# A change to a kernel

A Trainium2 kernel in raw Bass. Each change is traced through the code before it is run; then its result is given, and at the end why.

## The inputs

From the reference program:

~~~python
kernel_name = 'mk_macaron_d2_jaxref_r8_58c84e'
~~~

The reference program's inputs, by name, type and shape:

~~~text
L0_attn_x: float32 [32, 256, 128]
L0_attn_W_qkv: float32 [384, 128]
L0_attn_b_qkv: float32 [384]
L0_ffn_router_w: float32 [128, 8]
L0_ffn_w1: float32 [8, 128, 512]
L0_ffn_b1: float32 [8, 512]
L0_ffn_w2: float32 [8, 512, 128]
L0_ffn_b2: float32 [8, 128]
L0_ffn_gamma: float32 [8, 128]
L0_ffn_beta: float32 [8, 128]
L1_attn_w_q: float32 [128, 1024]
L1_attn_w_k: float32 [128, 1024]
L1_attn_w_v: float32 [128, 1024]
L1_attn_w_o: float32 [1024, 128]
L1_attn_rel_bias_table: float32 [32, 16]
L1_ffn_w_gate: float32 [352, 128]
L1_ffn_w_up: float32 [352, 128]
L1_ffn_w_down: float32 [128, 352]
~~~

## The kernel

This version passes the check below. Parts that the changes do not touch are left out, as marked.

~~~python
# ... lines 1 to 4 stand in the diff
F32 = mybir.dt.float32
F16 = mybir.dt.float16
I32 = mybir.dt.int32
U32 = mybir.dt.uint32
ALU = mybir.AluOpType
ACT = mybir.ActivationFunctionType
AX = mybir.AxisListType
P = 128
D = 128
SEQ = 256
BATCH = 32
TOKENS = BATCH * SEQ
TILES = TOKENS // P
GT = 4
GROUPS = TILES // GT
GN = GT * P
SEQ_TILES = SEQ // P
GROUP_SEQS = GN // SEQ
ALPHA = 0.99
RSQRT_MAGIC = float(0x5F3759DF)
NEWTON_STEPS = 3
class Memory:
    def __init__(self, nc, stack, prefix, clears=True):
        self.nc, self.stack, self.prefix = nc, stack, prefix
        self.sems = []
        if clears:
            stack.callback(self.clear)
    def clear(self):
        numbers = sorted(sem.num for sem in self.sems)
        firsts = [n for n in numbers if n - 1 not in numbers]
        lasts = [n for n in numbers if n + 1 not in numbers]
        if numbers:
            with self.nc.Block() as block:
                @block.sync
                def _(sp):
                    for first, last in zip(firsts, lasts):
                        sp.sem_clear(range(first, last + 1))
    def sb(self, name, shape, dtype=F32):
        return self.stack.enter_context(self.nc.sbuf_tensor(self.prefix + name, shape, dtype))
    def ps(self, name, shape, dtype=F32):
        return self.stack.enter_context(self.nc.psum_tensor(self.prefix + name, shape, dtype))
    def sem(self, name):
        self.sems.append(self.stack.enter_context(self.nc.semaphore(self.prefix + name)))
        return self.sems[-1]
class Chain:
    def __init__(self, eng, sem):
        self.eng, self.sem, self.n = eng, sem, 0
    def restart(self):
        self.eng.sem_clear(self.sem)
        self.n = 0
    def link(self, ins):
# ... lines 56 to 110 left out
def loop_groups(eng, first, last, body):
    if last > first:
        with eng.Fori(first, last) as i:
# ... lines 114 to 122 left out
def decay_attention(nc, name, x_res, ident, wqkv_dram, bqk_dram, bv_dram, decay_dram, combine):
    with ExitStack() as stack:
# ... lines 125 to 142 left out
        v_ps = m.ps("v_ps", [P, GT, D])
# ... lines 144 to 150 left out
        q_done, k_done, v_done = m.sem("q_done"), m.sem("k_done"), m.sem("v_done")
# ... lines 152 to 165 left out
        def _(v):
# ... lines 167 to 175 left out
            def values(i):
                v.wait_ge(v_done, i + 1)
                v.tensor_tensor(val[:], v_ps[:], bv[:].unsqueeze(1).to_broadcast([P, GT, D]), ALU.add).then_inc(v_ready, 1)
# ... lines 179 to 190 left out
            v.sem_inc(o_free, 1)
# ... lines 192 to 198 left out
        def _(act):
# ... lines 200 to 215 left out
            def body(i):
                if there(i, 1):
                    act.wait_ge(s_done, (i + 1) * GROUP_SEQS)
                    projections(i + 1)
                    act.wait_ge(v_done, i + 2)
# ... lines 221 to 236 left out
            act.wait_ge(v_done, 1)
# ... lines 238 to 241 left out
        def _(pe):
# ... lines 243 to 249 left out
            def project(i):
                pe.wait_ge(zT_ready, i + 1)
                pe.matmul(q_ps[:], wqkv[:, 0:D], zT[:], start=True, stop=True).then_inc(q_done, 1)
                pe.matmul(k_ps[:], wqkv[:, D:2 * D], zT[:], start=True, stop=True).then_inc(k_done, 1)
                if there(i, -1):
                    pe.wait_ge(v_ready, i)
                for r in range(GT):
                    ins = pe.matmul(v_ps[:, r, :], zT[:, r * P:(r + 1) * P], wqkv[:, 2 * D:3 * D], start=True, stop=True)
                ins.then_inc(v_done, 1)
            def scores(i):
                pe.wait_ge(q_ready, i + 1)
                pe.wait_ge(k_ready, i + 1)
                for b in range(GROUP_SEQS):
                    c = b * SEQ
                    pe.matmul(s_ps[b][:, 0:SEQ], kT[:, c:c + P], qT[:, c:c + SEQ], start=True, stop=True)
                    pe.matmul(s_ps[b][:, SEQ:SEQ + P], kT[:, c + P:c + SEQ], qT[:, c + P:c + SEQ],
                              start=True, stop=True).then_inc(s_done, 1)
            def outputs(i):
                pe.wait_ge(v_ready, i + 1)
                pe.wait_ge(o_free, i + 1)
                for b in range(GROUP_SEQS):
                    pe.wait_ge(s_ready, i * GROUP_SEQS + (b + 1))
                    t = b * SEQ_TILES
                    pe.matmul(o_ps[:, t, :], sT[:, b, 0:P], val[:, t, :], start=True, stop=True)
                    pe.matmul(o_ps[:, t + 1, :], sT[:, b, P:2 * P], val[:, t, :], start=True, stop=False)
                    ins = pe.matmul(o_ps[:, t + 1, :], sT[:, b, 2 * P:3 * P], val[:, t + 1, :], start=False, stop=True)
                ins.then_inc(o_done, 1)
            def body(i):
                scores(i)
                if there(i, 1):
                    project(i + 1)
                if there(i, 2):
                    turn(i + 2)
                outputs(i)
            pe.wait_ge(loaded, 64)
            turn(0)
            project(0)
# ... lines 287 to 300 left out
SET = 2
SET_TILES = SET * BLOCK_TILES
SETS = -(-(TOKENS * TOP_K // BLOCK_ROWS + EXPERTS - 1) // (2 * SET)) * 2
# ... lines 304 to 308 left out
RING = 4
# ... lines 310 to 330 left out
def route_tokens(nc, name, x_res, ident, a, w, dram_rows, scattered, stream):
    with ExitStack() as stack:
# ... lines 333 to 339 left out
        before = m.sb("before", [P, P], F16)
# ... lines 341 to 380 left out
        carried = m.sem("carried")
# ... lines 382 to 385 left out
        def step_pairs(eng, pair, behind_first=None):
            pair(0)
            if behind_first:
                behind_first()
            loop_groups(eng, 1, STEPS // 2 - 1, pair)
            pair(STEPS // 2 - 1)
# ... lines 392 to 422 left out
        def _(v):
# ... lines 424 to 461 left out
            def pair(j):
# ... lines 463 to 505 left out
            step_pairs(v, pair, keep_low_w1)
# ... lines 507 to 512 left out
        def _(act):
# ... lines 514 to 528 left out
            def pair(j):
# ... lines 530 to 540 left out
            step_pairs(act, pair, keep_high_w1)
# ... lines 542 to 544 left out
        def _(pe):
# ... lines 546 to 566 left out
            def pair(j):
# ... lines 568 to 574 left out
            step_pairs(pe, pair)
        @block.gpsimd
        def _(pool):
            def pair(j):
                for s in range(2):
                    pool.wait_ge(target_ready, j * 2 + (s + 1))
                    pool.sem_inc(carried, 1)
                    pool.wait_ge(z_doubled, j * 2 + (s + 1))
                    pool.sem_inc(carried, 1)
# ... lines 584 to 588 left out
            step_pairs(pool, pair)
            pool.wait_ge(scattered[0], STEPS // 2 * SCATTERS)
            pool.wait_ge(scattered[1], STEPS // 2 * SCATTERS)
def run_experts(nc, name, ident, w, dram_rows, dram_results, returned):
    with ExitStack() as stack:
        m = Memory(nc, stack, name)
        z = [m.sb(f"z{b}", [P, SET_TILES, ROW]) for b in range(RING)]
        slot = [m.sb(f"slot{b}", [P, SET_TILES], U32) for b in range(RING)]
# ... lines 597 to 614 left out
        slot_ready, zb_ready, result_ready = m.sem("slot_ready"), m.sem("zb_ready"), m.sem("result_ready")
        carried = m.sem("carried")
# ... lines 617 to 630 left out
        def load_values(table, kind, highest):
            _, values = nc.values_load_multi_w_load_instructions(
                table, engines=[kind], min_val=0, max_val=highest,
                skip_runtime_bounds_check_because="counted up from zero in whole blocks and clamped where the table is made")
# ... lines 635 to 643 left out
        def _(sp):
# ... lines 645 to 657 left out
            def ring(j):
                for q in range(RING):
                    n = j * RING + q
                    if behind(j, q, 3):
                        if not early(n, 1):
                            sp.wait_ge(z_turned, n * SET)
                            sp.sem_inc(carried, 1)
                            sp.wait_ge(zb_ready, n)
                            sp.sem_inc(carried, 1)
                            sp.wait_ge(slot_ready, n)
                            sp.sem_inc(carried, 1)
                        load_rows(n + 3, (q + 3) % RING)
                        load_b2(n + 3, (q + 3) % RING)
                    if behind(j, q, 1):
                        if not early(n, 3):
                            sp.wait_ge(result_ready, n - 2)
                            sp.sem_inc(carried, 1)
# ... lines 675 to 681 left out
        def _(pe):
# ... lines 683 to 716 left out
            pair = experts(mybir.EngineType.PE, 1, 2)
# ... lines 718 to 720 left out
            for n in range(SETS):
                following, pair = pair[:SET], pair[SET:]
                for b in range(SET):
# ... lines 724 to 728 left out
                    if b == 0 and not pair and n + 2 < SETS:
                        pair = experts(mybir.EngineType.PE, n + 2, min(2, SETS - n - 2))
                now = following
        @block.scalar
        def _(act):
# ... lines 734 to 745 left out
            def pair(j):
# ... lines 747 to 763 left out
            pair(0)
            loop_groups(act, 1, SETS // 2 - 1, pair)
            pair(SETS // 2 - 1)
        @block.vector
        def _(v):
# ... lines 769 to 785 left out
            def roots(first, last):
                at = slice(first * SET_TILES, last * SET_TILES)
# ... lines 788 to 828 left out
        def _(pool):
            def add_b2(n, nth, q):
                pool.wait_ge(z_loaded[q], nth * SET_LOADS + SET_LOADS)
                pool.sem_inc(carried, 1)
                pool.wait_ge(b2_loaded[q], nth * SET_LOADS + SET_LOADS)
                pool.sem_inc(carried, 1)
                if not early(n, RING):
                    pool.wait_ge(o_free, n - (RING - 1))
                    pool.sem_inc(carried, 1)
# ... lines 838 to 841 left out
            def take_slots(n, nth, q):
                if not early(n, RING):
                    pool.wait_ge(returned[q % 2], (nth * (RING // 2) + q // 2 - 1) * SET_RETURNS)
                    pool.sem_inc(carried, 1)
                pool.tensor_copy(slot[q][:], z[q][:, :, D:ROW].bitcast(U32).rearrange("p t o -> p (t o)")).then_inc(slot_ready, 1)
            def give_back(n, q):
                pool.wait_ge(result_ready, n + 1)
                pool.sem_inc(carried, 1)
                pool.wait_ge(slot_ready, n + 1)
                pool.sem_inc(carried, 1)
                for t in range(SET_TILES):
                    pool.indirect_dma_start(dram_results, bass.IndirectOffsetOnAxis(ap=slot[q][:, t:t + 1], axis=0),
# ... lines 854 to 870 left out
class Combine:
# ... lines 872 to 876 left out
    def allocate(self, m, groups):
# ... lines 878 to 881 left out
        self.carried = m.sem("carried")
    def load(self, sp, i, first):
        for h in range(self.HALVES):
            if not (isinstance(i, int) and i == 0):
                sp.wait_ge(self.landed[h], i * 16)
                sp.sem_inc(self.carried, 1)
            if h == 0 and first > 0:
                sp.wait_ge(self.added, i - (first - 1))
                sp.sem_inc(self.carried, 1)
# ... lines 891 to 916 left out
    def add_second(self, eng, i, first=0):
        eng.wait_ge(self.weighted, i + 1)
        eng.sem_inc(self.carried, 1)
# ... lines 920 to 923 left out
    def add(self, v, i, first=0):
# ... lines 925 to 927 left out
        v.sem_inc(self.carried, 1)
# ... lines 929 to 940 left out
class Fp4:
# ... lines 942 to 953 left out
    def peaks(self, v, src):
        return v.tensor_reduce(self.peak[:], self.blocked(src), AX.X, ALU.max, apply_absolute_value=True)
# ... lines 956 to 959 left out
    def scales(self, v, chain, src):
        chain.link(self.peaks(v, src))
        return self.scales_of_peaks(v, chain)
    def divide(self, eng, src):
        return eng.tensor_tensor(self.blocked(self.ratio[:]), self.blocked(src), self.per_block(self.inverse[:]), ALU.mult)
# ... lines 965 to 977 left out
class Fp4Stream:
# ... lines 979 to 989 left out
    def peaks(self, v, src):
        return v.tensor_reduce(self.peak, self.blocked(src), AX.X, ALU.max, apply_absolute_value=True)
# ... lines 992 to 999 left out
    def divide(self, eng, src, part=0, parts=1):
        at, size, blocks = self.width // parts * part, self.width // parts, self.blocks // parts
        inverse = self.inverse[:, part * blocks:(part + 1) * blocks]
        return eng.tensor_tensor(self.blocked(self.ratio[:, at:at + size]), self.blocked(src[:, at:at + size]),
# ... lines 1004 to 1063 left out
def fp4_ffn(nc, name, x_res, ident, w_up_gate, w_down, ln, raw_there, out_dram, attention):
    with ExitStack() as stack:
# ... lines 1066 to 1093 left out
        stored, carried = m.sem("stored"), m.sem("carried")
# ... lines 1095 to 1098 left out
        def _(sp):
            def store(i):
                sp.wait_ge(o_free, i + 2)
                sp.sem_inc(carried, 1)
# ... lines 1103 to 1109 left out
        def _(v):
# ... lines 1111 to 1166 left out
            v.sem_inc(o_free, 1)
# ... lines 1168 to 1239 left out
        def _(act):
# ... lines 1241 to 1311 left out
            last = GROUPS - 1
            finish(GROUPS)
            h_turn(last - 1, 1)
            h_size(last, 2)
            h_size(last, 3)
            h_turn(last - 1, 2)
            h_turn(last - 1, 3)
            for r in range(GT):
                h_turn(last, r)
        @block.tensor
        def _(pe):
# ... lines 1323 to 1331 left out
            def project(ps, done, half, n):
                for q in range(PAIR):
                    r = half * PAIR + q
                    ins = pe.matmul(ps[:, q, 0:INNER], zqT[:, r * P:(r + 1) * P], w_up_gate[:, n * INNER:(n + 1) * INNER],
                                    start=True, stop=True)
                ins.then_inc(done, 1)
            def project_gate(i, half):
# ... lines 1339 to 1341 left out
                project(gate_ps, gate_done, half, 0)
            def project_up(i, half):
                if there(i, -1) or half > 0:
                    pe.wait_ge(h_ready, i * HALVES + half)
                project(up_ps, up_done, half, 1)
# ... lines 1347 to 1368 left out
            def body(i):
                ahead, behind = there(i, 1), there(i, -1)
                if ahead:
# ... lines 1372 to 1376 left out
                if ahead:
# ... lines 1378 to 1381 left out
                if ahead:
# ... lines 1383 to 1395 left out
            last = GROUPS - 1
            h_turn(last, 0)
            for r in range(GT):
                if r + 1 < GT:
                    h_turn(last, r + 1)
                down(last, r)
HEADS = 16
D_HEAD = 64
# ... lines 1404 to 1406 left out
QUAD = 4
QUADS = HEADS // QUAD
PROBS = 8
SCORES = 4
TURNS = 16
NEGS = 4
OUTPUT_LAG = 9
# ... lines 1414 to 1417 left out
QUAD_PAIRS = QUAD // 2
Q, K, V = range(3)
# ... lines 1420 to 1423 left out
FIRST_BANK = ((Q, 0), (V, 0), (Q, 1), None)
SECOND_BANK = ((K, 0), None, (K, 1), (V, 1))
UNITS = GROUP_SEQS * QUAD
GROUP_UNITS = QUADS * UNITS
# ... lines 1428 to 1430 left out
DISTANCES = 2 * SEQ
class PositionBias:
    def __init__(self, nc, m, bias, a):
        self.bias, self.a = bias, a
        self.vec_dram = nc.dram_tensor("bias_by_distance", (HEADS, DISTANCES), F32, kind="Internal").ap()
# ... lines 1436 to 1438 left out
        self.reversed = m.sb("reversed", [P, SEQ_TILES, HEADS, SEQ])
# ... lines 1440 to 1448 left out
    def skew(self, sp):
        sp.wait_ge(self.written, 16)
        for t in range(SEQ_TILES):
            src = bass.AP(self.vec_dram.tensor, t * P, [[1, P], [DISTANCES, HEADS], [1, SEQ]])
            sp.dma_start(self.reversed[:, t, :, :], src).then_inc(self.skewed, 16)
# ... lines 1454 to 1459 left out
    def turn_round(self, act):
        act.wait_ge(self.skewed, 16 * SEQ_TILES)
        for t in range(SEQ_TILES):
            act.activation(self.bias[:, t, :, :], self.reversed[:, t, :, ::-1], ACT.Copy).then_inc(self.bias_ready, 1)
        act.wait_ge(self.bias_ready, SEQ_TILES)
# ... lines 1465 to 1467 left out
def combine_and_prepare(nc, name, x_res, ident, bias, w_up_gate, w_down, norms, combine, a):
    with ExitStack() as stack:
# ... lines 1470 to 1485 left out
        def _(act):
# ... lines 1487 to 1490 left out
            def weigh_groups(first, last):
                loop_groups(act, first, last, lambda i: combine.weigh_second(act, i))
# ... lines 1493 to 1528 left out
    LOADS = 16 * 4
    def __init__(self, m, a):
        self.a = a
        self.wqk = m.sb("wqk", [P, 2, HEADS // 2, D])
        self.wv = m.sb("wv", [P, HEADS * D_HEAD])
        self.wo = m.sb("wo", [P, HEADS // 2, D])
        self.loaded = m.sem("attention_loaded")
    def load(self, sp):
        sp.dma_start(self.wqk[:, Q], self.a["wq"]).then_inc(self.loaded, 16)
        sp.dma_start(self.wqk[:, K], self.a["wk"]).then_inc(self.loaded, 16)
        sp.dma_start(self.wv[:], self.a["wv"]).then_inc(self.loaded, 16)
        sp.dma_start(self.wo[:], self.a["wo"]).then_inc(self.loaded, 16)
    def wait(self, eng):
        eng.wait_ge(self.loaded, self.LOADS)
def bias_attention(nc, name, x_res, ident, bias, norms, weights, raw_done):
    with ExitStack() as stack:
        m = Memory(nc, stack, name)
        wqk, wv, wo = weights.wqk, weights.wv, weights.wo
        wqk_high = m.sb("wqk_high", [P, 2, HEADS // 2, D], F16)
        wqk_low = m.sb("wqk_low", [P, 2, HEADS // 2, D], F16)
        wv_high = m.sb("wv_high", [P, HEADS * D_HEAD], F16)
        wv_low = m.sb("wv_low", [P, HEADS * D_HEAD], F16)
        z = m.sb("z", [P, GT, D])
        shift = m.sb("shift", [P, TILES])
        zT = m.sb("zT", [P, 2, GN], F16)
        keyT = m.sb("keyT", [P, 2, GN], F16)
        qkT = [m.sb(f"qkT{b}", [P, 2, QUAD_PAIRS, GN]) for b in range(2)]
        val = [m.sb(f"val{b}", [P, 2, GT, QUAD * D_HEAD], F16) for b in range(2)]
        neg = [m.sb(f"neg{b}", [P, SEQ_TILES, SEQ]) for b in range(NEGS)]
        neg_max = [m.sb(f"neg_max{b}", [P, SEQ_TILES]) for b in range(NEGS)]
        prob = [m.sb(f"prob{b}", [P, SEQ_TILES, SEQ]) for b in range(PROBS)]
        total = [m.sb(f"total{b}", [P, SEQ_TILES]) for b in range(PROBS)]
        inverse = [m.sb(f"inverse{b}", [P, SEQ_TILES]) for b in range(PROBS)]
        parts = [m.sb(f"parts{b}", [P, 2, SEQ_TILES, SEQ], F16) for b in range(PROBS)]
        probT = [m.sb(f"probT{b}", [P, 2, SEQ_TILES, SEQ_TILES, P], F16) for b in range(TURNS)]
        scaled_inverse = [m.sb(f"scaled_inverse{b}", [P, SEQ_TILES]) for b in range(PROBS)]
        ctxT = [m.sb(f"ctxT{b}", [P, SEQ]) for b in range(CONTEXTS)]
        s_ps = [m.ps(f"s_ps{b}", [P, SEQ_TILES, SEQ]) for b in range(SCORES)]
        ctx_ps = m.ps("ctx_ps", [P, SEQ])
        o_ps = m.ps("o_ps", [P, GT, D])
        act_ps = m.ps("act_ps", [P, 512])
        v_ps = m.ps("v_ps", [P, 512])
        link = m.sem("link")
        stats_ready, z_ready, act_done, act_taken = m.sem("stats_ready"), m.sem("z_ready"), m.sem("act_done"), m.sem("act_taken")
        v_done, v_high, v_taken = m.sem("v_done"), m.sem("v_high"), m.sem("v_taken")
        s_done = [m.sem(f"s_done{h}") for h in range(2)]
        max_ready, part_high = m.sem("max_ready"), [m.sem(f"part_high{h}") for h in range(2)]
        part_low = [m.sem(f"part_low{h}") for h in range(2)]
        turned = [m.sem(f"turned{b}") for b in range(TURNS)]
        o_read, normalised, taken = m.sem("o_read"), m.sem("normalised"), m.sem("taken")
        exp_ready, inverse_ready = m.sem("exp_ready"), m.sem("inverse_ready")
# ... lines 1580 to 1586 stand in the diff
        PER_QUAD = len(FIRST_SLOTS)
        FIRST_LEAD, FIRST_USES = 1 + QUAD_PAIRS, QUADS * PER_QUAD + 1
        SECOND_LEAD, SECOND_USES = QUAD_PAIRS, QUADS * PER_QUAD
        Z_QUAD, Z_UNIT = 2, 2 * UNITS + 5
        VALUE_DOWN = VALUE_SCALE / (Z_SCALE * A_SCALE)
        OUT_SCALE = 1.0 / (PROB_SCALE * VALUE_SCALE)
        HIGH, LOW = range(2)
        SEQ_PAIRS = QUADS * QUAD_PAIRS
        def value(g, part, seq):
            return val[g % 2][:, part, seq * SEQ_TILES:(seq + 1) * SEQ_TILES, :].rearrange("p t d -> p (t d)")
        def last_group(i):
            return isinstance(i, int) and i == GROUPS - 1
        def first_group(i):
            return isinstance(i, int) and i == 0
        def unmade(i, g, n):
            return sum(slot <= n for slot in PAIR_SLOTS) if last_group(i) and g == QUADS - 1 else 0
        def behind_z(i, g):
            return 1 if g > Z_QUAD and not last_group(i) else 0
        def first_made(i, g, n):
            return i * FIRST_USES + (FIRST_LEAD + g * PER_QUAD + FIRST_SLOTS.index(n) + 1 + behind_z(i, g) - unmade(i, g, n))
        def second_made(i, g, n):
            return i * SECOND_USES + (SECOND_LEAD + g * PER_QUAD + SECOND_SLOTS.index(n) + 1 - unmade(i, g, n))
        def z_number(i):
            return 1 if first_group(i) else (i - 1) * FIRST_USES + (FIRST_LEAD + (Z_QUAD + 1) * PER_QUAD + 1)
        def first_number(i, g, n):
            if n == FIRST_VALUE:
                return first_made(i, g, n)
            if g > 0:
                return first_made(i, g - 1, n)
            return 2 + PAIR_SLOTS.index(n) if first_group(i) else first_made(i - 1, QUADS - 1, n)
        def second_number(i, g, n):
            if n == SECOND_VALUE:
                return second_made(i, g, n)
            if g > 0:
                return second_made(i, g - 1, n)
            return 1 + PAIR_SLOTS.index(n) if first_group(i) else second_made(i - 1, QUADS - 1, n)
        def high_number(i, g):
            return i * (QUADS + 1) + (1 + g + 1 + behind_z(i, g))
        def high_z_number(i):
            return 1 if first_group(i) else (i - 1) * (QUADS + 1) + (1 + Z_QUAD + 1 + 1)
        def pair_number(i, k):
            return i * (GROUP_UNITS // 2) + (k // 2 + 1)
        def quad_of(k):
            return k // UNITS
        def unit_behind(i, k, n):
            return (i, k + n) if k + n < GROUP_UNITS else (i + 1, k + n - GROUP_UNITS)
        def unit_before(i, k, n):
            if k >= n:
                return (i, k - n)
            return None if first_group(i) else (i - 1, k - n + GROUP_UNITS)
        def split_by(k):
            return SPLIT_BY[k % SPLIT_ROUND]
        def split_use(i, k):
            per_round = SPLIT_BY.count(split_by(k))
            rounds = GROUP_UNITS // SPLIT_ROUND
            return i * (rounds * per_round) + (k // SPLIT_ROUND * per_round + SPLIT_BY[:k % SPLIT_ROUND + 1].count(split_by(k)))
        def turn_use(i, k):
            return i * (GROUP_UNITS // TURNS) + (k // TURNS + 1)
        def follows(i, g):
            return (i, g + 1) if g + 1 < QUADS else (i + 1, 0)
        def early(i, k, n):
            return isinstance(i, int) and i * GROUP_UNITS + k < n
        def projection(i, g, n):
            return (*(follows(i, g) if n in PAIR_SLOTS else (i, g)), n)
        def has_slot(g, j, ahead):
            if (SECOND_BANK if j % 2 else FIRST_BANK)[j // 2] is None:
                return False
            return j // 2 not in PAIR_SLOTS or g + 1 < QUADS or ahead
        def slot_at(i, k, ahead):
            if k < GROUP_UNITS:
                return (i, quad_of(k), k % UNITS) if has_slot(quad_of(k), k % UNITS, ahead) else None
            return (i + 1, 0, 0) if ahead else None
        @block.sync
        def _(sp):
            def keep_keys(i):
                if first_group(i):
                    sp.wait_ge(s_done[0], pair_number(i, 0))
                else:
                    sp.wait_ge(v_done, second_number(i - 1, QUADS - 1, SECOND_VALUE))
                    sp.sem_inc(carried, 1)
                sp.dma_start(keyT[:], zT[:]).then_inc(key_ready, 16)
            def turn_parts(i, k):
                sp.wait_ge(part_low[split_by(k)], split_use(i, k))
                sp.sem_inc(carried, 1)
                if not early(i, k, TURNS):
                    sp.wait_ge(o_read, i * (GROUP_UNITS // 2) + ((k - TURNS) // 2 + 1))
                    sp.sem_inc(carried, 1)
                sp.dma_start_transpose(probT[k % TURNS][:].rearrange("p a t c q -> p (a t c) q"),
                                       parts[k % PROBS][:].rearrange("p a t n -> p (a t n)")).then_inc(turned[k % TURNS], 16)
            def group(i):
                keep_keys(i)
                for k in range(GROUP_UNITS):
# ... lines 1679 to 1682 left out
        def _(v):
            chain = Chain(v, link)
            def statistics_behind(i):
                v.wait_ge(o_added, i + 1)
                v.sem_inc(max_begun, 1)
                norms.raw(v, i * GT, GT, x_res)
            def biased_max(i, k):
                h = quad_of(k) * QUAD + k % QUAD
                v.wait_ge(s_done[k % 2], pair_number(i, k))
                if not early(i, k, NEGS):
                    v.wait_ge(exp_ready, i * GROUP_UNITS + (k - NEGS + 1))
                v.sem_inc(max_begun, 1)
                for t in range(SEQ_TILES):
                    ins = v.tensor_tensor_reduce(neg[k % NEGS][:, t, :], s_ps[k % SCORES][:, t, :], bias[:, t, h, :], -1.0, HUGE,
                                                 ALU.add, ALU.min, neg_max[k % NEGS][:, t:t + 1])
                ins.then_inc(max_ready, 1)
            def invert(i, k):
                v.wait_ge(exp_ready, i * GROUP_UNITS + (k + 1))
                v.reciprocal(inverse[k % PROBS][:], total[k % PROBS][:]).then_inc(inverse_ready, 1)
            def low_part(i, k):
                v.wait_ge(part_high[BY_VECTOR], split_use(i, k))
                for t in range(SEQ_TILES):
                    ins = v.scalar_tensor_tensor(parts[k % PROBS][:, LOW, t, :], prob[k % PROBS][:, t, :],
                                                 scaled_inverse[k % PROBS][:, t:t + 1], parts[k % PROBS][:, HIGH, t, :], ALU.mult, ALU.subtract)
                ins.then_inc(part_low[BY_VECTOR], 1)
            def keep_low_second(i, g):
                v.wait_ge(v_high, i * QUADS + (g + 1))
                v.scalar_tensor_tensor(value(g, LOW, 1), v_ps[:], VALUE_DOWN, value(g, HIGH, 1), ALU.mult, ALU.subtract).then_inc(v_taken, 1)
            def keep_low_z(i):
                v.wait_ge(high_ready, high_z_number(i))
                v.scalar_tensor_tensor(zT[:, 1, :], act_ps[:], Z_SCALE, zT[:, 0, :], ALU.mult, ALU.subtract)\
                    .then_inc(act_taken, 1)
            def take_queries(i, g, n):
                v.wait_ge(act_done, first_number(i, g, n))
                v.tensor_scalar(qkT[g % 2][:, Q, FIRST_BANK[n][1], :], act_ps[:], 1.0 / (Z_SCALE * A_SCALE), None, ALU.mult)\
                    .then_inc(act_taken, 1)
            def keep_low_first(i, g):
                v.wait_ge(high_ready, high_number(i, g))
                v.scalar_tensor_tensor(value(g, LOW, 0), act_ps[:], VALUE_DOWN, value(g, HIGH, 0), ALU.mult, ALU.subtract)\
                    .then_inc(act_taken, 1)
            def add_output(i):
                v.wait_ge(mixed, pair_number(i, GROUP_UNITS - 2))
                xs = x_res[:, bass.ds(i * GT, GT), :]
                v.tensor_tensor(xs, o_ps[:], xs, ALU.add).then_inc(o_added, 1)
            def body(i, first, ahead):
                for k in range(GROUP_UNITS):
                    g, j = quad_of(k), k % UNITS
                    if k + 3 < GROUP_UNITS or ahead:
                        biased_max(*unit_behind(i, k, 3))
# ... lines 1732 to 1735 left out
                    elif j % 2 == 0 and has_slot(g, j, ahead):
                        take_queries(*projection(i, g, j // 2))
                    if k == Z_UNIT + 1 and ahead:
# ... lines 1739 to 1741 left out
                    if k + 1 < GROUP_UNITS or ahead:
                        invert(*unit_behind(i, k, 1))
                    if k == OUTPUT_LAG + 1 and not first:
                        add_output(i - 1)
                    if k == OUTPUT_LAG + 2 and not first:
# ... lines 1747 to 1752 left out
            for of in (Q, K):
                v.wait_ge(qk_high, of + 1)
                v.scalar_tensor_tensor(wqk_low[:, of], wqk[:, of], A_SCALE, wqk_high[:, of], ALU.mult, ALU.subtract).then_inc(qk_low, 1)
# ... lines 1756 to 1759 left out
            v.scalar_tensor_tensor(wv_low[:], wv[:], A_SCALE, wv_high[:], ALU.mult, ALU.subtract).then_inc(wv_ready, 1)
# ... lines 1761 to 1767 left out
            last = GROUPS - 1
            add_output(last)
            statistics_behind(last)
        @block.scalar
        def _(act):
# ... lines 1773 to 1777 left out
            def high_part(i, k):
                act.wait_ge(normalised, split_use(i, k))
                if not early(i, k, PROBS):
                    act.wait_ge(turned[(k - PROBS) % TURNS], 16 * turn_use(*unit_before(i, k, PROBS)))
                act.activation(parts[k % PROBS][:, HIGH, :, :], prob[k % PROBS][:], ACT.Copy).then_inc(part_high[BY_POOL], 1)
            def exponent(i, k):
                act.wait_ge(max_ready, i * GROUP_UNITS + (k + 1))
                if not early(i, k, PROBS):
                    act.wait_ge(part_low[split_by(k)], split_use(i, k) - SPLIT_BY.count(split_by(k)))
                for t in range(SEQ_TILES):
# ... lines 1788 to 1790 left out
            def take_high_z(i):
                act.wait_ge(act_done, z_number(i))
                act.activation(zT[:, 0, :], act_ps[:], ACT.Copy, scale=Z_SCALE).then_inc(high_ready, 1)
            def take_high_first(i, g):
                act.wait_ge(act_done, first_number(i, g, FIRST_VALUE))
                act.activation(value(g, HIGH, 0), act_ps[:], ACT.Copy, scale=VALUE_DOWN).then_inc(high_ready, 1)
            def take_high_second(i, g):
                act.wait_ge(v_done, second_number(i, g, SECOND_VALUE))
                act.activation(value(g, HIGH, 1), v_ps[:], ACT.Copy, scale=VALUE_DOWN).then_inc(v_high, 1)
            def take_keys(i, g, n):
                act.wait_ge(v_done, second_number(i, g, n))
                act.activation(qkT[g % 2][:, K, SECOND_BANK[n][1], :], v_ps[:], ACT.Copy, scale=1.0 / (Z_SCALE * A_SCALE)).then_inc(v_taken, 1)
# ... lines 1803 to 1807 left out
            def body(i, first, ahead):
                for k in range(GROUP_UNITS):
                    g, j = quad_of(k), k % UNITS
# ... lines 1811 to 1814 left out
                    elif j % 2 and has_slot(g, j, ahead):
                        take_keys(*projection(i, g, j // 2))
                    if j % 2 == 0 and unit_before(i, k, OUTPUT_LAG + 1):
                        keep_context(*unit_before(i, k, OUTPUT_LAG + 1))
                    if k == Z_UNIT + 1 and ahead:
                        take_high_z(i + 1)
                    if k + 2 < GROUP_UNITS or ahead:
                        exponent(*unit_behind(i, k, 2))
                    before = unit_before(i, k, 2)
                    if before and split_by(before[1]) == BY_POOL:
                        high_part(*before)
                    if k == Z_UNIT - 5 and ahead:
# ... lines 1827 to 1829 left out
            for of in (Q, K):
                act.activation(wqk_high[:, of], wqk[:, of], ACT.Copy, scale=A_SCALE).then_inc(qk_high, 1)
# ... lines 1832 to 1834 left out
            act.activation(wv_high[:], wv[:], ACT.Copy, scale=A_SCALE).then_inc(wv_half, 1)
# ... lines 1836 to 1838 left out
            exponent(0, 1)
            body(0, True, True)
            for i in range(1, GROUPS - 1):
                body(i, False, True)
            body(GROUPS - 1, False, False)
            last = GROUPS - 1
            for k in range(GROUP_UNITS - 2, GROUP_UNITS):
                if split_by(k) == BY_POOL:
                    high_part(last, k)
            for k in range(GROUP_UNITS - OUTPUT_LAG - 1, GROUP_UNITS, 2):
                keep_context(last, k)
        @block.gpsimd
        def _(pool):
            def high_part(i, k):
                pool.wait_ge(inverse_ready, i * GROUP_UNITS + (k + 1))
                if not early(i, k, PROBS):
                    pool.wait_ge(turned[(k - PROBS) % TURNS], 16 * turn_use(*unit_before(i, k, PROBS)))
                pool.sem_inc(taken, 1)
                pool.tensor_scalar(scaled_inverse[k % PROBS][:], inverse[k % PROBS][:], PROB_SCALE, None, ALU.mult)
                for t in range(SEQ_TILES):
                    ins = pool.tensor_scalar(parts[k % PROBS][:, HIGH, t, :], prob[k % PROBS][:, t, :], inverse[k % PROBS][:, t:t + 1],
                                             PROB_SCALE, ALU.mult, ALU.mult)
                ins.then_inc(part_high[BY_VECTOR], 1)
            def normalise(i, k):
                pool.wait_ge(inverse_ready, i * GROUP_UNITS + (k + 1))
                pool.sem_inc(taken, 1)
                for t in range(SEQ_TILES):
                    ins = pool.tensor_scalar(prob[k % PROBS][:, t, :], prob[k % PROBS][:, t, :], inverse[k % PROBS][:, t:t + 1],
                                             PROB_SCALE, ALU.mult, ALU.mult)
                ins.then_inc(normalised, 1)
            def low_part(i, k):
                pool.wait_ge(part_high[BY_POOL], split_use(i, k))
                pool.tensor_tensor(parts[k % PROBS][:, LOW, :, :], prob[k % PROBS][:], parts[k % PROBS][:, HIGH, :, :], ALU.subtract)\
                    .then_inc(part_low[BY_POOL], 1)
            def body(i, ahead):
                for k in range(1, GROUP_UNITS, 2):
                    (high_part if split_by(k) == BY_VECTOR else normalise)(i, k)
                    if k + 1 < GROUP_UNITS or ahead:
                        behind = unit_behind(i, k, 1)
                        (high_part if split_by(behind[1]) == BY_VECTOR else normalise)(*behind)
                    for n in (3, 2):
                        before = unit_before(i, k, n)
                        if before and split_by(before[1]) == BY_POOL:
                            low_part(*before)
            high_part(0, 0)
            body(0, True)
            loop_groups(pool, 1, GROUPS - 1, lambda i: body(i, True))
            body(GROUPS - 1, False)
            for k in range(GROUP_UNITS - 2, GROUP_UNITS):
                if split_by(k) == BY_POOL:
# ... lines 1889 to 1906 stand in the diff
                    wide = QUAD * D_HEAD
# ... lines 1908 to 1949 stand in the diff
                    pe.wait_ge(v_taken, second_number(i, g, SECOND_VALUE))
                if not early(i, k, 2):
# ... lines 1952 to 2006 stand in the diff
class Stream:
    def __init__(self, m, x_res, ident, x_dram, ident_dram):
        self.x_res, self.ident, self.x_dram, self.ident_dram = x_res, ident, x_dram, ident_dram
        self.ident_in = m.sem("ident_in")
        self.x_in = [m.sem(f"x_in{n}") for n in range(STREAM_PARTS)]
    def load_part(self, eng, n):
        per = TILES // STREAM_PARTS
        eng.dma_start(self.x_res[:, n * per:(n + 1) * per, :], self.x_dram[:, n * per:(n + 1) * per, :]).then_inc(self.x_in[n], 16)
    def load_ident(self, eng):
        eng.dma_start(self.ident[:], self.ident_dram).then_inc(self.ident_in, 16)
    def wait_part(self, eng, n):
        eng.wait_ge(self.x_in[n], 16)
    def wait_ident(self, eng):
        eng.wait_ge(self.ident_in, 16)
def build(nc, a, out):
    x_dram = a["x"].rearrange("(t p) d -> p t d", p=P)
    out_dram = out.rearrange("(t p) d -> p t d", p=P)
    with ExitStack() as stack:
        m = Memory(nc, stack, "top_", clears=False)
        x_res = m.sb("x_res", [P, TILES, D])
        ident = m.sb("ident", [P, P])
        stream = Stream(m, x_res, ident, x_dram, a["ident"])
        w_up_gate = m.sb("w_up_gate", [P, 2 * INNER])
        w_down = m.sb("w_down", [P, CHUNK_COUNT, P])
        bias = m.sb("bias", [P, SEQ_TILES, HEADS, SEQ])
        norms = LayerNorm(m, TILES, 1e-5)
        dram_rows, dram_results = sparse_buffers(nc)
        routes = {"gate": m.sb("gate", [P, TOP_K, TILES])}
        combine, raw_there = None, False
        for n, phase in enumerate(PHASES):
            if phase[0] == "A" and phase[1] == "0":
                decay_attention(nc, f"p{n}_", x_res, ident, a["wqkv"], a["bqk"], a["bv"], a["decay"], combine)
            if phase[0] == "M":
                left = moe(nc, f"p{n}_", x_res, ident, a, dram_rows, dram_results, routes, m, stream if n == 0 else None)
            if phase[0] == "C":
                combine_and_prepare(nc, f"p{n}_", x_res, ident, bias, w_up_gate, w_down, norms, combine, a)
                raw_there = combine is not None
            if phase[0] == "F":
                next_weights = AttentionWeights(m, a) if PHASES[n + 1:n + 2] == ("A1",) else None
                fp4_ffn(nc, f"p{n}_", x_res, ident, w_up_gate, w_down, norms, raw_there, out_dram if n == len(PHASES) - 1 else None,
                        next_weights)
                raw_there = False
            if phase == "A1":
                bias_attention(nc, f"p{n}_", x_res, ident, bias, norms, next_weights, sum(RAW_BESIDE_END))
                raw_there = True
            combine = left if phase[0] == "M" else None
def shape_constants():
    k = np.arange(P)[:, None]
    q = np.arange(SEQ)[None, :]
    def decayed(dist):
# ... lines 2057 to 2096 left out
def kernel(**inputs):
    import concourse.bacc as bacc
    from concourse.bass_utils import run_bass_kernel_spmd
# ... lines 2100 to 2108 left out
~~~

## The check

Each version is built for the chip and then run in the instruction-level simulator with its race detector on. The run must end, and the outputs must be finite and agree with the reference within bounds. A version can fail by a data race, a semaphore race, a deadlock, NaN or inf, wrong values, a read of memory that it has not written, or a refusal by the build. The simulator fills memory that was never written with NaN and refuses most reads of bytes that still belong to an earlier tile.

## Change 1, to the kernel above

~~~diff
--- before.py
+++ after.py
@@ -1,4 +1,5 @@
 from contextlib import ExitStack
+from functools import partial
 import numpy as np
 import concourse.bass as bass
 import concourse.mybir as mybir
@@ -1580,7 +1581,7 @@
         ctx_kept, mixed, o_added = m.sem("ctx_kept"), m.sem("mixed"), m.sem("o_added")
         qk_high, qk_low = m.sem("qk_high"), m.sem("qk_low")
         wv_half, wv_ready = m.sem("wv_half"), m.sem("wv_ready")
-        carried = m.sem("carried")
+        carried, told = m.sem("carried"), m.sem("told")
         high_ready, key_ready = m.sem("high_ready"), m.sem("key_ready")
         max_begun = m.sem("max_begun")
         block = stack.enter_context(nc.Block())
@@ -1889,18 +1890,26 @@
                     low_part(GROUPS - 1, k)
         @block.tensor
         def _(pe):
-            def turn_z(i):
+            def turn_z_ready(i):
                 pe.wait_ge(z_ready, i + 1)
                 if not first_group(i):
                     pe.wait_ge(act_taken, z_number(i) - 1)
+            def turn_z(i, next_ready=None):
                 for r in range(GT):
+                    if r == GT - 1:
+                        tell(next_ready)
                     ins = pe.transpose(act_ps[:, r * P:(r + 1) * P], z[:, r, :], ident[:])
                 ins.then_inc(act_done, 1)
-            def three_passes(out, lhsT, rhs, start=True, stop=True):
-                pe.matmul(out, lhsT[0], rhs[0], start=start, stop=False)
+            def tell(next_ready):
+                if next_ready:
+                    next_ready()
+                    pe.sem_inc(told, 1)
+            def three_passes(out, lhsT, rhs, next_ready=None):
+                pe.matmul(out, lhsT[0], rhs[0], start=True, stop=False)
                 pe.matmul(out, lhsT[0], rhs[1], start=False, stop=False)
-                return pe.matmul(out, lhsT[1], rhs[0], start=False, stop=stop)
-            def project(out, g, use):
+                tell(next_ready)
+                return pe.matmul(out, lhsT[1], rhs[0], start=False, stop=True)
+            def project(out, g, use, next_ready):
                 src = zT if g <= 1 else keyT
                 of, n = use
                 if of == V:
@@ -1908,42 +1917,51 @@
                     cols = slice(g * wide, (g + 1) * wide)
                     for t in range(SEQ_TILES):
                         toks = slice((n * SEQ_TILES + t) * P, (n * SEQ_TILES + t + 1) * P)
-                        ins = three_passes(out[:, t * wide:(t + 1) * wide], (src[:, 0, toks], src[:, 1, toks]), (wv_high[:, cols], wv_low[:, cols]))
+                        ins = three_passes(out[:, t * wide:(t + 1) * wide], (src[:, 0, toks], src[:, 1, toks]), (wv_high[:, cols], wv_low[:, cols]),
+                                           next_ready if t + 1 == SEQ_TILES else None)
                     return ins
                 pair = g * QUAD_PAIRS + n
-                return three_passes(out, (wqk_high[:, of, pair, :], wqk_low[:, of, pair, :]), (src[:, 0, :], src[:, 1, :]))
-            def project_first(i, g, n):
+                return three_passes(out, (wqk_high[:, of, pair, :], wqk_low[:, of, pair, :]), (src[:, 0, :], src[:, 1, :]), next_ready)
+            def first_ready(i, g, n):
                 pe.wait_ge(act_taken, first_number(i, g, n) - 1)
                 if g == 2 and n == 0:
                     pe.wait_ge(key_ready, i * 16 + 16)
-                project(act_ps[:], g, FIRST_BANK[n]).then_inc(act_done, 1)
-            def project_second(i, g, n):
+            def second_ready(i, g, n):
                 number = second_number(i, g, n)
                 if not (isinstance(number, int) and number == 1):
                     pe.wait_ge(v_taken, number - 1)
-                project(v_ps[:], g, SECOND_BANK[n]).then_inc(v_done, 1)
-            def project_slot(i, g, j):
+            def project_first(i, g, n, next_ready=None):
+                project(act_ps[:], g, FIRST_BANK[n], next_ready).then_inc(act_done, 1)
+            def project_second(i, g, n, next_ready=None):
+                project(v_ps[:], g, SECOND_BANK[n], next_ready).then_inc(v_done, 1)
+            def slot_ready(i, g, j):
                 if first_group(i) and g == 0 and j == 2 * FIRST_VALUE:
                     pe.wait_ge(wv_ready, 1)
-                (project_second if j % 2 else project_first)(*projection(i, g, j // 2))
-            def scores(i, k):
+                (second_ready if j % 2 else first_ready)(*projection(i, g, j // 2))
+            def project_slot(i, g, j, next_ready):
+                (project_second if j % 2 else project_first)(*projection(i, g, j // 2), next_ready)
+            def scores_ready(i, k):
                 g, b, pair = quad_of(k), k % UNITS // QUAD, k % QUAD // 2
                 if b == 0:
                     pe.wait_ge(act_taken, first_number(i, g, PAIR_SLOTS[pair]))
                     pe.wait_ge(v_taken, second_number(i, g, PAIR_SLOTS[pair]))
                 if not early(i, k, SCORES):
                     pe.wait_ge(max_ready, i * GROUP_UNITS + (k + 2 - SCORES))
+            def scores(i, k, next_ready=None):
+                g, b, pair = quad_of(k), k % UNITS // QUAD, k % QUAD // 2
                 toks = slice(b * SEQ, (b + 1) * SEQ)
                 for t in range(SEQ_TILES):
                     rows = slice(b * SEQ + t * P, b * SEQ + (t + 1) * P)
+                    if t + 1 == SEQ_TILES:
+                        tell(next_ready)
                     for h in range(2):
                         half = slice(h * D_HEAD, (h + 1) * D_HEAD)
                         ins = pe.matmul(s_ps[(k + h) % SCORES][:, t, :], qkT[g % 2][half, Q, pair, rows], qkT[g % 2][half, K, pair, toks],
                                         start=True, stop=True)
                         if t + 1 == SEQ_TILES:
                             ins.then_inc(s_done[h], 1)
-            def outputs(i, k):
-                g, b, hd = quad_of(k), k % UNITS // QUAD, k % QUAD
+            def outputs_ready(i, k):
+                g = quad_of(k)
                 if k % UNITS == 0:
                     pe.wait_ge(act_taken, first_number(i, g, FIRST_VALUE))
                 if k % UNITS == QUAD:
@@ -1952,55 +1970,94 @@
                     pe.wait_ge(ctx_kept, pair_number(i, k) - 1)
                 for h in range(2):
                     pe.wait_ge(turned[(k + h) % TURNS], 16 * turn_use(i, k + h))
+            def outputs(i, k, next_ready=None):
+                g, b, hd = quad_of(k), k % UNITS // QUAD, k % QUAD
                 for c in range(SEQ_TILES):
                     for of, by in ((HIGH, HIGH), (HIGH, LOW), (LOW, HIGH)):
+                        if c == SEQ_TILES - 1 and of == LOW:
+                            tell(next_ready)
                         for h in range(2):
                             cols = slice((hd + h) * D_HEAD, (hd + h + 1) * D_HEAD)
                             ins = pe.matmul(ctx_ps[h * D_HEAD:(h + 1) * D_HEAD, :].rearrange("p (t q) -> p t q", q=P),
                                             val[g % 2][:, of, b * SEQ_TILES + c, cols], probT[(k + h) % TURNS][:, by, :, c, :],
                                             start=c == 0 and of == by, stop=c == SEQ_TILES - 1 and of == LOW)
                 ins.then_inc(o_read, 1)
-            def mix(i, k):
-                b, pair = k % UNITS // QUAD, quad_of(k) * QUAD_PAIRS + k % QUAD // 2
+            def mix_ready(i, k):
                 pe.wait_ge(ctx_kept, pair_number(i, k))
                 if k == 0 and not first_group(i):
                     pe.wait_ge(o_added, i)
+            def mix(i, k, next_ready=None):
+                b, pair = k % UNITS // QUAD, quad_of(k) * QUAD_PAIRS + k % QUAD // 2
                 for t in range(SEQ_TILES):
+                    if t + 1 == SEQ_TILES:
+                        tell(next_ready)
                     ins = pe.matmul(o_ps[:, b * SEQ_TILES + t, :], ctxT[k // 2 % CONTEXTS][:, t * P:(t + 1) * P], wo[:, pair, :],
                                     start=k == 0 and t == 0, stop=pair == SEQ_PAIRS - 1, skip_group_check=True)
                 ins.then_inc(mixed, 1)
             def body(i, first, ahead):
-                for k in range(GROUP_UNITS):
-                    g, j = quad_of(k), k % UNITS
+                def mix_at(k):
+                    return unit_before(i, k, OUTPUT_LAG + 2) if k != OUTPUT_LAG + 2 else None
+                def late_mix_at(k):
+                    return unit_before(i, k, OUTPUT_LAG + 4) if k == OUTPUT_LAG + 4 else None
+                def ready_at(k):
                     if k % 2 == 0 and (k + SCORES < GROUP_UNITS or ahead):
-                        scores(*unit_behind(i, k, SCORES))
-                    if k % 2:
-                        if unit_before(i, k, OUTPUT_LAG):
-                            outputs(*unit_before(i, k, OUTPUT_LAG))
-                        for n in {OUTPUT_LAG + 2: (), OUTPUT_LAG + 4: (4, 2)}.get(k, (2,)):
-                            if unit_before(i, k, OUTPUT_LAG + n):
-                                mix(*unit_before(i, k, OUTPUT_LAG + n))
+                        return partial(scores_ready, *unit_behind(i, k, SCORES))
+                    if k == GROUP_UNITS:
+                        return None
+                    if k % 2 and unit_before(i, k, OUTPUT_LAG):
+                        return partial(outputs_ready, *unit_before(i, k, OUTPUT_LAG))
+                    return slot_ready_at(k)
+                def slot_ready_at(k):
                     slot = slot_at(i, k + 1, ahead)
                     if slot:
-                        project_slot(*slot)
+                        return partial(slot_ready, *slot)
                     if k == Z_UNIT and ahead:
-                        turn_z(i + 1)
+                        return partial(turn_z_ready, i + 1)
+                    return None if nothing_at(k) else ready_at(k + 1)
+                def nothing_at(k):
+                    return k % 2 and not unit_before(i, k, OUTPUT_LAG) and not slot_at(i, k + 1, ahead)
+                for k in range(GROUP_UNITS):
+                    if k % 2 == 0 and (k + SCORES < GROUP_UNITS or ahead):
+                        if k > 0 and nothing_at(k - 1):
+                            scores_ready(*unit_behind(i, k, SCORES))
+                        scores(*unit_behind(i, k, SCORES), slot_ready_at(k))
+                    if k % 2 and unit_before(i, k, OUTPUT_LAG):
+                        late, usual = late_mix_at(k), mix_at(k)
+                        mix_first = late or usual
+                        outputs(*unit_before(i, k, OUTPUT_LAG), partial(mix_ready, *mix_first) if mix_first else slot_ready_at(k))
+                        if late:
+                            mix(*late, partial(mix_ready, *usual))
+                        if usual:
+                            mix(*usual, slot_ready_at(k))
+                    slot = slot_at(i, k + 1, ahead)
+                    if slot:
+                        project_slot(*slot, ready_at(k + 1))
+                    if k == Z_UNIT and ahead:
+                        turn_z(i + 1, ready_at(k + 1))
             weights.wait(pe)
+            turn_z_ready(0)
             turn_z(0)
             pe.wait_ge(qk_low, 2)
             for n in PAIR_SLOTS:
+                first_ready(0, 0, n)
                 project_first(0, 0, n)
+                second_ready(0, 0, n)
                 project_second(0, 0, n)
             for k in range(0, SCORES, 2):
+                scores_ready(0, k)
                 scores(0, k)
-            project_slot(0, 0, 0)
+            slot_ready(0, 0, 0)
+            project_slot(0, 0, 0, partial(scores_ready, 0, SCORES))
             body(0, True, True)
             loop_groups(pe, 1, GROUPS - 1, lambda i: body(i, False, True))
             body(GROUPS - 1, False, False)
             last = GROUPS - 1
             for k in range(GROUP_UNITS - OUTPUT_LAG + 1, GROUP_UNITS, 2):
+                mix_ready(last, k - 2)
                 mix(last, k - 2)
+                outputs_ready(last, k)
                 outputs(last, k)
+            mix_ready(last, GROUP_UNITS - 2)
             mix(last, GROUP_UNITS - 2)
 PHASES = ("M0", "A0", "M1", "C1", "F0", "A1", "F1")
 STREAM_PARTS = 4
~~~

### Trace

1. Diff in order.
- Import of `partial`.
- A semaphore `told` beside `carried`, created through `m.sem`.
- `turn_z` is split into `turn_z_ready` (`z_ready`, `act_taken`) and the transposes into `act_ps`.
- `tell` runs the next piece's waits, then `pe.sem_inc(told, 1)`.
- `three_passes`, `project`, `project_first/second/slot`, `scores`, `outputs` and `mix` lose their waits to `*_ready` functions and call `tell` just before their last matmuls (banks `act_ps`, `v_ps`, `s_ps`, `ctx_ps`, `o_ps`).
- `body` chooses the next piece through `ready_at`, `slot_ready_at`, `nothing_at`, `mix_at` and `late_mix_at`.
- The prologue and tail call the ready functions explicitly.

2. Constants. GROUPS=16, UNITS=8, GROUP_UNITS=32, OUTPUT_LAG=9, SCORES=4. The bank tables give first slots 0,1,2 and second slots 0,2,3; pair slots 0 and 2; Z_UNIT=21. A slot exists at j=0,1,2,4,5,7 and none at j=3,6. So `slot_at(k+1)` is empty at k mod 8 = 2 and 5. At k=21 the transpose piece fills the gap when `ahead`.

3. `told`: is any wait able to race on it? Only PE increments it, nothing waits on it, and `Memory.clear` clears it in a later Block like `carried`. No buffer is added, so no space sum is needed.

4. Is every piece preceded by its own waits? First group: `project_slot(0,0,0, partial(scores_ready,0,4))` covers scores at k=0. Scores at k=0 tell slot 1; slot 1 tells `ready_at(1)`, which has no outputs and goes to slot 2 with `wv_ready`. At k=2 there is no slot, so scores(6) tells `ready_at(3)`, which is slot 4. Slot 5 at k=4 tells `ready_at(5)`: no outputs, no slot, so `nothing_at(5)` gives None, and k=6 calls `scores_ready` explicitly because `nothing_at(5)` holds. k=9 and k=11 have outputs but no mix: `mix_at(9)` is None by `unit_before`, `mix_at(11)` by its exception, and outputs tell the slot. k=13 runs outputs(4), mix(0), mix(2), the same sequence as the removed `(4, 2)` tuple.

5. Middle group, k=21: outputs(12) tells mix(10), mix tells `turn_z_ready(i+1)`, `turn_z` tells `ready_at(22)`, scores of unit 26. k=31: mix tells slot (i+1,0,0), that slot tells `ready_at(32)`, scores of (i+1,4), which is exactly the first piece of the next body. That carries across the loop edge, and from group 14 into 15: unit 4 has b=1, so only `max_ready` is waited for and `last_group` does not enter.

6. Last group. k=23 and 24 have no pair slots; the chain goes to scores(28), then outputs. k=27: slot 28 is absent, `ready_at(28)` has no scores and falls through `slot_ready_at(28)` to `ready_at(29)`, outputs(20). k=29 falls to slot 31, issued at k=30, which tells outputs(22). k=31 reaches `ready_at(32)`, None. The tail runs k=24..30 with explicit waits for every mix and outputs. Coverage is complete.

7. The real danger: a wait now stands before the increment of the current piece. Does any awaited event need that increment? Outputs(k-9) then mix(k-11): the mix waits for `ctx_kept` at pair_number(k-11), which equals pair_number(k-9)-1, already waited for by outputs. For mix(0) followed by mix(2) at k=13, outputs(4) already waited for count 2 of its group, so `CONTEXTS` (left out) does not matter. `o_added >= i` needs `add_output(i-1)` at vector step 10, which needs mixed of unit 30, issued at k=9. No cycle.

8. Scores(k+4) holding `s_done`, then a second slot at k+1: it needs the previous second use taken. Take_keys for slot k-1 stands at scalar step k-1, ahead of exponent(k+1). Earlier steps need maxima up to unit k, from scores issued at k-4 or earlier. After the V slot (j=7) the low part is taken on vector step 7, which has needed biased_max(10), issued with scores at k=6. Next user is slot 9, hoisted into scores(12). The vector's maximum of unit 12 is only at step 9. Closed.

9. A second slot at k+1 (or scores alone, k mod 8 = 2) then outputs(k-8). `ctx_kept` needs context of unit k-10, kept at scalar step k; outputs(k-10) was issued at k-1. `turned` needs parts of units k-8 and k-7. Pool makes its low parts at its step k-5; scalar high parts come two units late. The vector's `low_part` position is in left-out lines; it would have to lag more than 7 units to need the held `v_done` or `s_done(k+4)`, consumed at step k+1. Nothing printed suggests that.

10. Mix or outputs, then the first slot k+1: it needs the prior act_ps user taken at vector step k-1 or earlier. That step does biased_max(k+2), whose scores were issued at k-3. Special case in group 0: scores(6) at k=2 holds its increment for slot 4, needing `act_taken` 5: z, two queries, slot 0, value slot 2. The printed `elif j % 2 == 0` would send j=2 to take_queries unless the left-out first branch takes j=2, so the value is taken at step 2, before biased_max(6) at step 3.

11. A first slot or a mix, then scores(k+5): `max_ready` must reach k+3, i.e. units through k+2, from vector step k-1. At k mod 8 = 5 the pair-1 scores also need slot 5's keys: taken at scalar step 5 before keep_context. For `turn_z` at k=21, scores(26) need `act_taken` 12 within the group, not 13, so z itself is not required; `v_taken` 10 is slot 21's keys. `turn_z_ready` asks for 12 also. No self-dependency.

12. Prologue: slot 0's last pass waits for `max_ready` 2. The body starts at biased_max(3), so units 0 to 2 belong to the vector prologue, fed by scores(0,0) and scores(0,2), already issued. `wv_ready` stands before the vector body, while slot 1 is first taken by scalar in its body at k=1.

13. Memory order: each wait moved earlier stays ahead of its access in PE program order, and PE matmuls start and complete in order as the Trainium skill's TensorE page states. Values and operands are unchanged; start/stop flags match the old defaults. The extra `sem_inc` touches only `told`, so it being dispatched before a matmul completes signals nothing.

14. Weighing: no uncovered wait and no cycle appears. The riskiest change is outputs_ready hoisted before scores(k+4)'s `s_done`; it closes through `keep_context` at scalar step k and `biased_max(*unit_behind(i, k, 3))`, which needs that score only at step k+1. The residual doubt is a hang through left-out queue positions. The forecast is a pass.

Verdict before the run: it passes the check (chance of passing: 88 in 100).

### Result

The version passed the check. It also gave the right result on a Trainium2 chip.

## Why change 1 passed

A near version deadlocked:

~~~text
DeadlockException: Deadlock detected!
simulate(): machine quiescent with 13 timeline(s) still parked — deadlock:
  Core 0: ACT waits for PE, PE waits for ACT.
  The program has branches, so an instruction said to be still to come may never run.
  Core 0: ACT is stuck at I-28030 (Activation, kernel.py:1803): p5_v_done (Sem111) is 3 and must be >= 4. PE I-32960 (Matmult, kernel.py:1911) would add 1, but comes 1 instruction after I-32959, where PE is stuck; 32 more instructions would add to it.
[cut]
~~~

From that version to this one:

~~~diff
--- before.py
+++ after.py
@@ -2014,7 +2014,11 @@
                     if k == Z_UNIT and ahead:
                         return partial(turn_z_ready, i + 1)
-                    return ready_at(k + 1)
+                    return None if nothing_at(k) else ready_at(k + 1)
+                def nothing_at(k):
+                    return k % 2 and not unit_before(i, k, OUTPUT_LAG) and not slot_at(i, k + 1, ahead)
                 for k in range(GROUP_UNITS):
                     if k % 2 == 0 and (k + SCORES < GROUP_UNITS or ahead):
+                        if k > 0 and nothing_at(k - 1):
+                            scores_ready(*unit_behind(i, k, SCORES))
                         scores(*unit_behind(i, k, SCORES), slot_ready_at(k))
                     if k % 2 and unit_before(i, k, OUTPUT_LAG):
~~~

The piece most at risk is slot 5 of quad 0 in the first group, which makes the keys that scores of unit 10 read. It is issued at k=4 and tells `ready_at(5)`. At k=5 there is no earlier unit for outputs, and slot 6 is absent, so without the new test the call falls through to `ready_at(6)`, which is `scores_ready(0, 10)`. That asks `v_taken` to reach `second_number(0, 1, 2)` = 2+2 = 4. The fourth `v_taken` comes from `take_keys`, after `v_done` 4, and `v_done` 4 sits on slot 5's last matmul, behind the wait.

The near version stopped there: `p5_v_done` is 3 and must be at least 4, PE I-32960 would add it, and PE is stuck one instruction before. The printed part of the message does not name PE's wait. It says that PE waits for ACT, and of the waits in `scores_ready(0, 10)` only `v_taken` is one that ACT raises: in the printed code `act_taken` and `max_ready` come from the vector engine.

`return None if nothing_at(k) else ready_at(k + 1)` ends the look-ahead at k=5, and `scores_ready(*unit_behind(i, k, SCORES))` makes the wait at k=6, after slot 5 has signalled. In later groups k=5 has outputs, so pieces stand between. The deciding rule comes from the code: a wait hoisted before a piece's last matmul must not need that piece's own increment.

The trace in hindsight. The forecast was right, but only part of the reason was reached. Step 4 followed `nothing_at(5)` to the explicit `scores_ready` at k=6, yet treated it as coverage and did not say that slot 5 would otherwise wait on its own `v_done`. Step 11 found that these scores need slot 5's keys, for the later case with a mix between. Step 14 is false in "The riskiest change is outputs_ready hoisted before scores(k+4)'s `s_done`": the near run broke at slot 5's last pass, held behind the wait for unit 10's scores. The counts rechecked, 12 and 10 in step 11 and 5 in step 10, hold. Steps 8, 9, 10 and 12 leaned on left-out queue positions; the pass settles in the simulator that none of them hangs.

To carry over. When the next piece's waits are moved in front of the current piece's last instruction, check each fall-through for a next piece that consumes the current one's result, above all in the first group where the usual pieces between them are missing.
